# A change to a kernel

A Trainium2 kernel in Tile. Each change is traced through the code before it is run; then its result is given, and at the end why.

## The inputs

From the reference program:

~~~python
kernel_name = 'mk_xattn_seq_d2_seqx_r2_c9be3d'
~~~

The reference program's inputs, by name, type and shape:

~~~text
x: float32 [8, 100, 512]
ctx_1024: float32 [8, 722, 512]
L0_xattn_wq: float32 [512, 512]
L0_xattn_bq: float32 [512]
L0_xattn_wk: float32 [512, 512]
L0_xattn_bk: float32 [512]
L0_xattn_wv: float32 [512, 512]
L0_xattn_bv: float32 [512]
L0_xattn_wo: float32 [512, 512]
L0_xattn_bo: float32 [512]
L0_xattn_ln1_g: float32 [512]
L0_xattn_ln1_b: float32 [512]
L0_xattn_ln2_g: float32 [512]
L0_xattn_ln2_b: float32 [512]
L0_xattn_w1: float32 [512, 2048]
L0_xattn_b1: float32 [2048]
L0_xattn_w2: float32 [2048, 512]
L0_xattn_b2: float32 [512]
L1_xattn_Wq: float32 [512, 1024]
L1_xattn_Wk: float32 [512, 1024]
L1_xattn_Wv: float32 [512, 1024]
L1_xattn_Wfc: float32 [1024, 512]
L1_xattn_gamma: float32 [512]
L1_xattn_beta: float32 [512]
~~~

## The kernel

This version passes the check below.

~~~python
from contextlib import ExitStack
import concourse.bass as bass
import concourse.tile as tile
from concourse import mybir
from concourse._compat import with_exitstack
from concourse.masks import make_identity
F32 = mybir.dt.float32
F16 = mybir.dt.float16
I32 = mybir.dt.int32
AF = mybir.ActivationFunctionType
ALU = mybir.AluOpType
AX = mybir.AxisListType
B, SQ, SK, E, FF = 8, 100, 722, 512, 2048
KC = E // 128
HALF = SK // 2
NCH = 6
ROWS = [128, 128, 128, 128, 128, SK - 640]
SQP = 112
TERMS = ((0, 0), (0, 1), (1, 0))
GROUPS = ((0, 6), (6, 11), (11, 16))
MS = 2.0 ** 15
@with_exitstack
def xattn_kernel(
    ctx: ExitStack, tc: tile.TileContext,
    x, cx, wq, bq, wk, bk, wv, bv, wo, bo, g1, b1ln, g2, b2ln, w1, b1, w2, b2,
    Wq, Wk, Wv, Wfc, gamma, beta, out,
):
    nc = tc.nc
    const = ctx.enter_context(tc.tile_pool(name="const", bufs=1))
    pool = ctx.enter_context(tc.tile_pool(name="work", bufs=2))
    setup = ExitStack()
    sp = setup.enter_context(tc.tile_pool(name="setup", bufs=1))
    dram = ctx.enter_context(tc.tile_pool(name="scratch", bufs=1, space=bass.MemoryType.DRAM))
    ps_s = ctx.enter_context(tc.tile_pool(name="ps_s", bufs=2, space=bass.MemoryType.PSUM))
    ps_o = ctx.enter_context(tc.tile_pool(name="ps_o", bufs=1, space=bass.MemoryType.PSUM))
    ps_m = ctx.enter_context(tc.tile_pool(name="ps_m", bufs=1, space=bass.MemoryType.PSUM))
    ps_p = ctx.enter_context(tc.tile_pool(name="ps_p", bufs=2, space=bass.MemoryType.PSUM))
    ones = const.tile([128, 128], F32, name="ones")
    nc.vector.memset(ones, 1.0)
    ident = const.tile([128, 128], F32, name="ident")
    make_identity(nc, ident)
    ident16 = const.tile([128, 128], F16, name="ident16")
    nc.vector.tensor_copy(ident16, ident)
    mvt = [const.tile([128, NCH, 2], F32, name=f"mv_{i}") for i in range(2)]
    for t in mvt:
        nc.vector.memset(t, 0.0)
    P16 = [const.tile([SQP, 2, 768], F16, name=f"p16_{i}") for i in range(3)]
    PT = [const.tile([128, 12, 128], F16, name=f"pt_{i}") for i in range(4)]
    P32 = [const.tile([128, SK], F32, name=f"p32_{i}") for i in range(2)]
    KSR = [const.tile([128, 4, 768], F16, name=f"ks_{i}") for i in range(4)]
    HL = [const.tile([128, 2 * E], F16, name=f"hl_{i}") for i in range(3)]
    for t in HL:
        nc.vector.memset(t[64:128], 0.0)
    NM = [const.tile([SQ, 98], F16, name=f"nm_{i}") for i in range(2)]
    def clear_padding0():
        for t in NM:
            nc.gpsimd.memset(t, 0.0)
        for t in PT:
            nc.gpsimd.memset(t[:, :, SQ:128], 0.0)
        for t in KSR:
            nc.gpsimd.memset(t[96:98], MS)
            nc.gpsimd.memset(t[:, :, SK:], 0.0)
    def clear_padding1():
        for t in P16:
            nc.gpsimd.memset(t[96:SQP], 0.0)
            nc.gpsimd.memset(t[:, :, SK:768], 0.0)
    counters = {}
    def ring(name, tiles):
        i = counters.get(name, 0)
        counters[name] = i + 1
        return tiles[i % len(tiles)]
    def cols(ap, n, name):
        t = const.tile([128, n], F32, name=name)
        nc.scalar.dma_start(out=t, in_=ap.rearrange("(c p) -> p c", p=128))
        return t
    g1c = cols(g1, KC, "g1c")
    b1lc = cols(b1ln, KC, "b1lc")
    bqc = cols(bq, KC, "bqc")
    bkc = cols(bk, KC, "bkc")
    bvc = cols(bv, KC, "bvc")
    g2c = cols(g2, KC, "g2c")
    b2lc = cols(b2ln, KC, "b2lc")
    b1c = cols(b1, FF // 128, "b1c")
    def psum(shape=(128, 512)):
        return ps_p.tile(list(shape), F32, tag="pp", name="pp")
    def psum_misc():
        return ps_m.tile([128, 512], F32, tag="pm", name="pm")
    def small(n=1, dt=F32, tag="sm"):
        return pool.tile([128, n], dt, tag=f"{tag}{n}", name=f"{tag}{n}", bufs=4)
    def pow2(s, inv, u, k, n):
        t = small(n, I32, "pa")
        nc.vector.tensor_single_scalar(t, u.bitcast(I32), 23, ALU.logical_shift_right)
        t2 = small(n, I32, "pb")
        nc.vector.tensor_scalar(t2, t, 1, None, ALU.add)
        nc.vector.tensor_single_scalar(t, t2, 1, ALU.logical_shift_right)
        nc.vector.tensor_scalar(t2, t, -1, 205 - k, ALU.mult, ALU.add)
        nc.vector.tensor_single_scalar(s.bitcast(I32), t2, 23, ALU.logical_shift_left)
        if inv is not None:
            nc.vector.tensor_scalar(t, t2, -1, 254, ALU.mult, ALU.add)
            nc.vector.tensor_single_scalar(inv.bitcast(I32), t, 23, ALU.logical_shift_left)
    def rsqrt(v, eps, n, p=128, scale=1.0):
        a = small(n, tag="ra")
        nc.vector.tensor_scalar(a[:p], v, eps, None, ALU.add)
        i = small(n, I32, "ri")
        nc.vector.tensor_single_scalar(i[:p], a[:p].bitcast(I32), 1, ALU.logical_shift_right)
        yi = small(n, I32, "ry")
        nc.vector.tensor_scalar(yi[:p], i[:p], -1, 0x5F3759DF, ALU.mult, ALU.add)
        nc.vector.tensor_scalar(a[:p], a[:p], -0.5, None, ALU.mult)
        y = yi.bitcast(F32)
        for it in range(3):
            t = small(n, tag="rt")
            nc.vector.tensor_tensor(t[:p], y[:p], y[:p], ALU.mult)
            nc.vector.tensor_tensor(t[:p], t[:p], a[:p], ALU.mult)
            y2 = small(n, tag="rz")
            nc.vector.scalar_tensor_tensor(y2[:p], t[:p], 1.5, y[:p], ALU.add, ALU.mult)
            y = y2
        if scale != 1.0:
            nc.vector.tensor_scalar(y[:p], y[:p], scale, None, ALU.mult)
        return y
    def colsum(src, n, p=128):
        ps = psum_misc()
        nc.tensor.matmul(out=ps[:, :n], lhsT=ones[:p, :], rhs=src, start=True, stop=True)
        return ps[:, :n]
    def split(hi, lo, src, on_act=False):
        if on_act:
            nc.scalar.copy(hi, src)
        else:
            nc.vector.tensor_copy(hi, src)
        nc.gpsimd.tensor_tensor(lo, src, hi, ALU.subtract)
    XS = 4.0
    SC = const.tile([128, 2, 33], F32, name="SC")
    IO, I1, I2, IQ, IK, IV, IF = 0, 1, 9, 17, 21, 25, 29
    def weighted_rows(raw, c):
        acc = nat()[:, : raw.shape[2]]
        nc.vector.tensor_scalar(acc, raw[:, 0, :], c[:, 0:1], None, ALU.mult)
        for kc in range(1, KC):
            nc.vector.scalar_tensor_tensor(acc, raw[:, kc, :], c[:, kc : kc + 1], acc, ALU.mult, ALU.add)
        return acc
    def bias_cols(dst, raw, bcol, add):
        n = raw.shape[2] // 128
        if n == 4:
            ps = psum_misc()
            for oc in range(n):
                for kc in range(KC):
                    nc.tensor.matmul(
                        out=ps[:, oc : oc + 1], lhsT=raw[:, kc, oc * 128 : (oc + 1) * 128], rhs=bcol[:, kc : kc + 1],
                        start=(kc == 0), stop=(kc == KC - 1))
        else:
            acc = weighted_rows(raw, bcol)
            ps = psum_misc()
            for oc in range(n):
                nc.tensor.matmul(
                    out=ps[:, oc : oc + 1], lhsT=acc[:, oc * 128 : (oc + 1) * 128], rhs=ones[:, :1], start=True, stop=True)
        nc.vector.tensor_tensor(dst, ps[:, :n], add, ALU.add)
    sig0 = const.tile([128, 1], F32, name="sig0")
    inv0 = const.tile([128, 3], F32, name="inv0")
    raw0, bias0, w0, bscaled = {}, {}, {}, {}
    def load0(name, w):
        raw0[name] = sp.tile([128, KC, E], F32, tag="raw", name=f"raw_{name}", bufs=3)
        nc.sync.dma_start(out=raw0[name], in_=w.rearrange("(c p) n -> p c n", p=128))
    def bias_of(name, bc):
        bb = const.tile([128, KC], F32, name=f"bias_{name}")
        bias_cols(bb, raw0[name], b1lc, bc)
        bias0[name] = bb
    def weight0(i, name):
        r = raw0[name]
        u = small(8, tag="u0")
        w = pool.tile([128, 2, KC, E], F16, tag="wres", name="wres", bufs=4)
        for kc in range(KC):
            nc.scalar.activation(w[:, 0, kc, :], r[:, kc, :], AF.Square, scale=g1c[:, kc : kc + 1], accum_out=u[:, kc : kc + 1])
        if name == "v":
            nc.vector.memset(u[:, KC:], 0.0)
        else:
            nc.vector.tensor_tensor(u[:, KC:], bias0[name], bias0[name], ALU.mult)
        us = small(2, tag="us")
        nc.vector.tensor_reduce(us, colsum(u, 8).rearrange("p (a c) -> p a c", c=KC), AX.X, ALU.add)
        ut = small(1, tag="ut")
        nc.vector.scalar_tensor_tensor(ut, us[:, 0:1], float(E), us[:, 1:2], ALU.mult, ALU.add)
        nc.vector.tensor_scalar(ut, ut, 2.0, None, ALU.mult)
        s = small(1, tag="s0")
        pow2(s, inv0[:, i : i + 1], ut, 0, 1)
        gs = small(4, tag="gs")
        nc.vector.tensor_scalar(gs, g1c, s, 1.0 / XS, ALU.mult, ALU.mult)
        for kc in range(KC):
            if name == "v":
                split_piece(w[:, 0, kc, :], w[:, 1, kc, :], r[:, kc, :], gs[:, kc : kc + 1])
            else:
                nc.gpsimd.tensor_scalar(r[:, kc, :], r[:, kc, :], gs[:, kc : kc + 1], None, ALU.mult)
                split(w[:, 0, kc, :], w[:, 1, kc, :], r[:, kc, :], True)
        w0[name] = w
        if name != "v":
            bs = const.tile([128, KC], F32, name=f"bs_{name}")
            nc.vector.tensor_scalar(bs, bias0[name], s, None, ALU.mult)
            bscaled[name] = bs
    def split_piece(dst_hi, dst_lo, raw, s):
        nc.scalar.activation(dst_hi, raw, AF.Copy, scale=s)
        nc.vector.scalar_tensor_tensor(dst_lo, raw, s, dst_hi, ALU.mult, ALU.subtract)
    QD0 = dram.tile([E, 2, B * SQ], F16, name="QD0")
    QD1 = dram.tile([2 * E, 2, B * SQ], F16, name="QD1")
    WOS = dram.tile([KC, 128, 2, E], F16, name="WOS")
    W1S = dram.tile([FF // 128, 128, KC, 2, 128], F16, name="W1S")
    W2S = dram.tile([FF // 128, 128, 2, E], F16, name="W2S")
    WQS = dram.tile([8, 128, KC, 2, 128], F16, name="WQS")
    WFS = dram.tile([8, 128, 2, E], F16, name="WFS")
    X1 = dram.tile([B, SQ, E], F32, name="X1")
    X2 = dram.tile([B, SQ, E], F32, name="X2")
    def nat():
        return pool.tile([128, E], F32, tag="nat", name="nat", bufs=4)
    def hlt():
        return ring("hl", HL)
    def xs():
        return more.tile([SQ, E], F32, tag="xs", name="xs", bufs=4)
    def wst():
        return more.tile([128, 1024], F16, tag="wst", name="wst", bufs=4)
    def brow(row):
        t = xs()
        nc.sync.dma_start(out=t, in_=row.partition_broadcast(SQ))
        return t
    ucol = const.tile([128, B], F32, name="ucol")
    ctxT = {}
    def prep0(b):
        def group(g):
            if g == 0:
                ctxT[0, b] = pool.tile([128, 8, 736], F16, tag="ctxT", name="ctxT")
            T = ctxT[0, b]
            mv = mvt[b % 2]
            ts = []
            for c in range(3 * g, 3 * g + 3):
                n = ROWS[c]
                t = nat()
                nc.sync.dma_start(out=t[:n], in_=cx[b, c * 128 : c * 128 + n, :])
                st = small(6, tag="st")
                nc.vector.bn_stats(st[:n], t[:n])
                nc.vector.bn_aggr(mv[:n, c, :], st[:n])
                ts.append(t)
            rs = rsqrt(mv[:, 3 * g : 3 * g + 3, 1], 1e-5, 3, scale=XS)
            for j, c in enumerate(range(3 * g, 3 * g + 3)):
                n, t = ROWS[c], ts[j]
                nc.vector.tensor_scalar(t[:n], t[:n], mv[:n, c, 0:1], rs[:n, j : j + 1], ALU.subtract, ALU.mult)
                h = hlt()
                split(h[:n, :E], h[:n, E:], t[:n], True)
                m = (n + 15) // 16 * 16
                nc.sync.dma_start_transpose(T[:, :, c * 128 : c * 128 + m], h[:m])
            if g == 1:
                m2 = small(6, tag="m2")
                nc.vector.tensor_tensor(m2, mv[:, :, 0], mv[:, :, 0], ALU.mult)
                nc.vector.tensor_tensor(m2, m2, mv[:, :, 1], ALU.add)
                nc.vector.tensor_reduce(ucol[:, b : b + 1], m2, AX.X, ALU.max)
        return [(2.0, lambda g=g: group(g)) for g in range(2)]
    sc1 = const.tile([128, B], F32, name="sc1")
    isc1 = const.tile([128, B], F32, name="isc1")
    def ctx_scales():
        ps = colsum(ucol, B)
        u = small(B)
        nc.vector.tensor_scalar(u, ps, float(E), None, ALU.mult)
        pow2(sc1, isc1, u, 8, B)
    def prep1(b):
        def chunk(c):
            if c == 0:
                ctxT[1, b] = pool.tile([128, 8, 736], F16, tag="ctxT", name="ctxT")
            T = ctxT[1, b]
            n = ROWS[c]
            t = nat()
            nc.sync.dma_start(out=t[:n], in_=cx[b, c * 128 : c * 128 + n, :])
            h = hlt()
            s = sc1[:n, b : b + 1]
            nc.scalar.activation(h[:n, :E], t[:n], AF.Copy, scale=s)
            nc.vector.scalar_tensor_tensor(h[:n, E:], t[:n], s, h[:n, :E], ALU.mult, ALU.subtract)
            m = (n + 15) // 16 * 16
            nc.sync.dma_start_transpose(T[:, :, c * 128 : c * 128 + m], h[:m])
        return [(0.7, lambda c=c: chunk(c)) for c in range(NCH)]
    Vt, KSt, QSt = {}, {}, {}
    def unit_of(u):
        return (0, u, 0) if u < B else (1, (u - B) // 2, (u - B) % 2)
    w1res = {}
    def proj_v(u):
        L, b, hf = unit_of(u)
        def chunk(c):
            if c == 0:
                Vt[u] = pool.tile([128, NCH, 1056], F16, tag="V", name="V")
                if L == 0:
                    nc.gpsimd.memset(Vt[u].rearrange("p c (h e) -> p c h e", e=66)[:, :, :, 64:65], 1.0)
            hd = 32 if L == 0 else 64
            if L == 0:
                V = Vt[u].rearrange("p c (h e) -> p c h e", e=66)
                hi, lo = V[:, :, :, 32:64], V[:, :, :, 0:32]
            else:
                V = Vt[u][:, :, :1024].rearrange("p c (h t d) -> p c h t d", t=2, d=hd)
                hi, lo = V[:, :, :, 0, :], V[:, :, :, 1, :]
            w = w0["v"] if L == 0 else w1res["v", hf]
            T = ctxT[L, b]
            n = ROWS[c]
            ps = psum()
            for i, (a, w_) in enumerate(TERMS):
                for kc in range(KC):
                    nc.tensor.matmul(
                        out=ps[:n], lhsT=T[:, a * KC + kc, c * 128 : c * 128 + n], rhs=w[:, w_, kc, :],
                        start=(i == 0 and kc == 0), stop=(i == 2 and kc == KC - 1))
            pv = ps[:n].rearrange("p (h d) -> p h d", d=hd)
            nc.scalar.copy(hi[:n, c], pv)
            nc.vector.tensor_tensor(lo[:n, c], pv, hi[:n, c], ALU.subtract)
        return [(2.6, lambda c=c: chunk(c)) for c in range(NCH)]
    def load_q(u, oc=None):
        L, b, hf = unit_of(u)
        if L == 0:
            if u not in QSt:
                QSt[u] = pool.tile([128, 16, SQ], F16, tag="QS", name="QS")
            q = QSt[u]
            src = QD0.rearrange("(g d) t k -> d g t k", d=32)
            hs = slice(0, 16) if oc is None else slice(4 * oc, 4 * oc + 4)
            for r, t in enumerate((0, 0, 1)):
                nc.sync.dma_start(out=q[32 * r : 32 * r + 32, hs], in_=src[:, hs, t, b * SQ : (b + 1) * SQ])
        else:
            q = pool.tile([128, 16, SQ], F16, tag="QS", name="QS").rearrange("p (t h) q -> p t h q", t=2)
            src = QD1.rearrange("(g d) t k -> d g t k", d=64)
            for r in range(2):
                for t in range(2):
                    nc.sync.dma_start(
                        out=q[64 * r : 64 * r + 64, t],
                        in_=src[:, 8 * hf : 8 * hf + 8, t, b * SQ : (b + 1) * SQ])
            QSt[u] = q
    def proj_k(u):
        L, b, hf = unit_of(u)
        kn = {}
        def piece(oc, j):
            w = w0["k"] if L == 0 else w1res["k", hf]
            T = ctxT[L, b]
            if j == 0:
                kn[oc] = pool.tile([128, 2, SK], F16, tag="KN", name="KN", bufs=2)
            K = kn[oc]
            ps = psum()
            sl = slice(j * HALF, (j + 1) * HALF)
            for i, (a, w_) in enumerate(TERMS):
                for kc in range(KC):
                    nc.tensor.matmul(
                        out=ps[:, :HALF], lhsT=w[:, w_, kc, oc * 128 : (oc + 1) * 128], rhs=T[:, a * KC + kc, sl],
                        start=(i == 0 and kc == 0), stop=(i == 2 and kc == KC - 1))
            if L == 0:
                bias = bscaled["k"][:, oc : oc + 1]
                nc.scalar.activation(K[:, 0, sl], ps[:, :HALF], AF.Identity, bias=bias)
                nc.vector.scalar_tensor_tensor(K[:, 1, sl], ps[:, :HALF], bias, K[:, 0, sl], ALU.add, ALU.subtract)
            else:
                nc.scalar.copy(K[:, 0, sl], ps[:, :HALF])
                nc.vector.tensor_tensor(K[:, 1, sl], ps[:, :HALF], K[:, 0, sl], ALU.subtract)
            if j == 1:
                stack(oc)
        def stack(oc):
            K = kn[oc]
            if L == 0:
                KSt[u, oc] = KS = ring("ks", KSR)
                KD = dram.tile([128, 2, SK], F16, tag="KD", name="KD", bufs=4)
                nc.sync.dma_start(out=KD, in_=K)
                src = KD.rearrange("(h d) t k -> d h t k", d=32)
                for r in range(3):
                    nc.sync.dma_start(out=KS[32 * r : 32 * r + 32, :, :SK], in_=src[:, :, r % 2, :])
            else:
                if oc % 2 == 0:
                    KSt[u, oc // 2] = ring("ks", KSR)
                KS = KSt[u, oc // 2]
                for j in range(2):
                    for t in range(2):
                        nc.sync.dma_start(
                            out=KS[64 * t : 64 * t + 64, 2 * (oc % 2) + j, :SK], in_=K[64 * j : 64 * j + 64, t, :])
            if u == 0:
                load_q(u, oc)
            elif oc == 3:
                load_q(u)
        return [(2.0, lambda oc=oc, j=j: piece(oc, j)) for oc in range(4) for j in range(2)]
    sums, Ot, On = {}, {}, {}
    fo = const.tile([128, 2, 8], F32, name="fo")
    sig1 = const.tile([128, 4, B], F32, name="sig1")
    def scores(u, h):
        L, b, hf = unit_of(u)
        S = ps_s.tile([128, 2, 512], F32, tag="S", name="S")
        KS, q = KSt[u, h // 4], QSt[u]
        for j in range(2):
            sl = slice(j * HALF, (j + 1) * HALF)
            if L == 0:
                nc.tensor.matmul(
                    out=S[:SQ, j, :HALF], lhsT=q[:96, h, :], rhs=KS[:96, h % 4, sl], start=True, stop=True)
            else:
                for t in range(2):
                    nc.tensor.matmul(
                        out=S[:SQ, j, :HALF], lhsT=q[:, t, h, :], rhs=KS[:, h % 4, sl], start=(t == 0), stop=(t == 1))
        nm = small(1, tag="nm")
        nc.vector.tensor_reduce(nm[:SQ], S[:SQ, :, :HALF], AX.XY, ALU.max, negate=True)
        return S, nm
    def negated(nm):
        nz = ring("nm", NM)
        nc.vector.tensor_scalar(nz[:, 96:97], nm[:SQ], 1.0 / MS, None, ALU.mult)
        nc.vector.scalar_tensor_tensor(nz[:, 97:98], nm[:SQ], 1.0 / MS, nz[:, 96:97], ALU.mult, ALU.subtract)
        return nz
    def front0(u, h, nz):
        KS, q = KSt[u, h // 4], QSt[u]
        T = ps_s.tile([128, 2, 512], F32, tag="S", name="ST")
        nc.tensor.matmul(out=T[:98, 0, 400 : 400 + SQ], lhsT=nz, rhs=ident16[:SQ, :SQ], start=True, stop=True)
        nc.scalar.copy(q[96:98, h, :], T[96:98, 0, 400 : 400 + SQ])
        for c in range(NCH):
            nc.tensor.matmul(
                out=T[:, c // 3, (c % 3) * SQ : (c % 3) * SQ + SQ], lhsT=KS[:98, h % 4, c * 128 : c * 128 + 128],
                rhs=q[:98, h, :], start=True, stop=True)
        P = ring("p32", P32)[:, : 6 * SQ].rearrange("p (c q) -> p c q", q=SQ)
        nc.scalar.activation(
            P.rearrange("p (a c) q -> p a (c q)", a=2), T[:, :, : 3 * SQ], AF.Exp, scale=sig0)
        pt = ring("pt", PT)
        nc.scalar.copy(pt[:, 0:6, :SQ], P)
        nc.gpsimd.tensor_tensor(pt[:, 6:12, :SQ], P, pt[:, 0:6, :SQ], ALU.subtract)
        return pt
    def front1(u, h, S, nm):
        L, b, hf = unit_of(u)
        if h == 0:
            sums[u] = pool.tile([128, 8], F32, tag="sums", name="sums", bufs=3)
        sg = sig1[:SQ, 2 * hf + h // 4, b : b + 1]
        nb = small(1, tag="nb")
        nc.vector.tensor_tensor(nb[:SQ], nm[:SQ], sg, ALU.mult)
        P = ring("p32", P32)[:SQ]
        nc.scalar.activation(
            P.rearrange("p (a k) -> p a k", a=2), S[:SQ, :, :HALF], AF.Exp, bias=nb[:SQ], scale=sg,
            accum_out=sums[u][:SQ, h : h + 1])
        p16 = ring("p16", P16)
        if h % 2 == 0:
            nc.vector.tensor_copy(p16[:SQ, 0, :SK], P)
        else:
            nc.scalar.copy(p16[:SQ, 0, :SK], P)
        nc.gpsimd.tensor_tensor(p16[:SQ, 1, :SK], P, p16[:SQ, 0, :SK], ALU.subtract)
        pt = ring("pt", PT)
        nc.sync.dma_start_transpose(pt[:, :, 0:SQP], p16.rearrange("p t k -> p (t k)"))
        return pt
    def head_back(u, h, pt):
        L, b, hf = unit_of(u)
        g, (h0, h1) = [(g, r) for g, r in enumerate(GROUPS if L == 0 else ((0, 8),)) if r[0] <= h < r[1]][0]
        if h == h0:
            Ot[u, g] = ps_o.tile([128, 512], F32, tag="O", name="O")
        O = Ot[u, g]
        j = h - h0
        if L == 0:
            V = Vt[u].rearrange("p c (h e) -> p c h e", e=66)
            for c in range(NCH):
                n = ROWS[c]
                nc.tensor.matmul(
                    out=O[:, j * 65 : j * 65 + 65], lhsT=pt[:n, c, :], rhs=V[:n, c, h, 0:65],
                    start=(c == 0), stop=False)
                nc.tensor.matmul(
                    out=O[:, j * 65 + 32 : j * 65 + 65], lhsT=pt[:n, 6 + c, :], rhs=V[:n, c, h, 32:65],
                    start=False, stop=(c == NCH - 1))
        else:
            V = Vt[u][:, :, :1024].rearrange("p c (h t d) -> p c h t d", t=2, d=64)
            for c in range(NCH):
                n = ROWS[c]
                for i, (a, t) in enumerate(TERMS):
                    nc.tensor.matmul(
                        out=O[:, j * 64 : j * 64 + 64], lhsT=pt[:n, 6 * a + c, :], rhs=V[:n, c, h, t, :],
                        start=(c == 0 and i == 0), stop=(c == NCH - 1 and i == 2))
        if h == h1 - 1:
            finish_o(u, g, h0, h1)
    def finish_o(u, g, h0, h1):
        L, b, hf = unit_of(u)
        rc = small(8, tag="rc")
        if g == 0:
            On[u] = pool.tile([SQ, E], F32, tag="On", name="On", bufs=1)
        if L == 0:
            n = h1 - h0
            O = Ot[u, g][:SQ, : n * 65].rearrange("p (h e) -> p h e", e=65)
            nc.vector.reciprocal(rc[:SQ, :n], O[:, :, 64])
            o = On[u][:, h0 * 32 : h1 * 32].rearrange("p (h d) -> p h d", d=32)
            nc.vector.tensor_reduce(o, O[:, :, 0:64].rearrange("p h (t d) -> p h d t", t=2), AX.X, ALU.add)
            nc.vector.tensor_tensor(o, o, rc[:SQ, :n].unsqueeze(2).to_broadcast([SQ, n, 32]), ALU.mult)
        else:
            nc.vector.reciprocal(rc[:SQ], sums[u][:SQ])
            nc.vector.tensor_tensor(rc[:SQ], rc[:SQ], fo[:SQ, hf], ALU.mult)
            nc.vector.tensor_tensor(
                On[u].rearrange("p (h d) -> p h d", d=64), Ot[u, g][:SQ].rearrange("p (h d) -> p h d", d=64),
                rc[:SQ].unsqueeze(2).to_broadcast([SQ, 8, 64]), ALU.mult)
    def to_T(src, dst, s=None):
        o = hlt()[:SQP]
        if s is None:
            split(o[:SQ, :E], o[:SQ, E:], src)
        else:
            nc.vector.tensor_scalar(o[:SQ, :E], src, s, None, ALU.mult)
            nc.vector.scalar_tensor_tensor(o[:SQ, E:], src, s, o[:SQ, :E], ALU.mult, ALU.subtract)
        nc.sync.dma_start_transpose(dst, o)
    OTt = {}
    def o_transposed(u):
        OTt[u] = more.tile([128, 8, SQP], F16, tag="OT", name="OT", bufs=2)
        to_T(On[u], OTt[u])
    def project_out(u_list, scr):
        ps = psum()
        n = KC * len(u_list)
        for k in range(n):
            w = wst().rearrange("p (t n) -> p t n", t=2)
            nc.sync.dma_start(out=w, in_=scr[k])
            OT = OTt[u_list[k // KC]]
            for i, (a, w_) in enumerate(TERMS):
                nc.tensor.matmul(
                    out=ps[:SQ], lhsT=OT[:, a * KC + k % KC, :SQ], rhs=w[:, w_, :],
                    start=(k == 0 and i == 0), stop=(k == n - 1 and i == 2))
        return ps
    boB = const.tile([SQ, E], F32, name="boB")
    invo = const.tile([128, 1], F32, name="invo")
    yT, hT, acc, x2T = {}, {}, {}, {}
    def mean_rs(src, eps, scale=1.0):
        st = small(6, tag="st")
        nc.vector.bn_stats(st[:SQ], src)
        mv = small(2, tag="mv")
        nc.vector.bn_aggr(mv[:SQ], st[:SQ])
        return mv, rsqrt(mv[:SQ, 1:2], eps, 1, SQ, scale)
    def post0(b):
        def fn():
            xb = xs()
            nc.sync.dma_start(out=xb, in_=x[b])
            nc.gpsimd.tensor_tensor(xb, xb, boB, ALU.add)
            ps = project_out([b], WOS)
            x1 = xs()
            nc.vector.scalar_tensor_tensor(x1, ps[:SQ], invo[:SQ], xb, ALU.mult, ALU.add)
            nc.sync.dma_start(out=X1[b], in_=x1)
        return [(0.1, lambda: o_transposed(b)), (2.0, lambda: None), (2.8, fn)]
    b1p = const.tile([128, FF // 128], F32, name="b1p")
    inv1 = const.tile([128, 8], F32, name="inv1")
    shb = const.tile([128, 8], F32, name="shb")
    ish = const.tile([128, 1], F32, name="ish")
    inv2 = const.tile([128, 1], F32, name="inv2")
    invf = const.tile([128, 1], F32, name="invf")
    def pairT(t, i):
        return t[:, i, :].rearrange("p (b q) -> p b q", b=2)[:, :, :SQ]
    def ffn(p):
        def norm(j):
            b = 2 * p + j
            acc[b] = a0 = xs()
            nc.sync.dma_start(out=a0, in_=X1[b])
            mv, rs = mean_rs(a0, 1e-5, XS)
            y = xs()
            nc.vector.tensor_scalar(y, a0, mv[:SQ, 0:1], rs[:SQ], ALU.subtract, ALU.mult)
            if j == 0:
                yT[p] = more.tile([128, 8, 2 * SQP], F16, tag="yT", name="yT", bufs=1)
            to_T(y, yT[p][:, :, j * SQP : (j + 1) * SQP])
            nc.gpsimd.tensor_tensor(a0, a0, brow(b2), ALU.add)
        hp = {}
        def up(f):
            if f % 4 == 0:
                hp[0] = more.tile([128, 4, 2 * SQ], F32, tag="big", name="h", bufs=3)
            w = wst().rearrange("p (c t n) -> p c t n", c=KC, t=2)
            nc.sync.dma_start(out=w, in_=W1S[f])
            ps = psum()
            for i, (a, w_) in enumerate(TERMS):
                for kc in range(KC):
                    nc.tensor.matmul(
                        out=ps[:, : 2 * SQ].rearrange("p (b q) -> p b q", b=2), lhsT=w[:, kc, w_, :],
                        rhs=pairT(yT[p], a * KC + kc), start=(i == 0 and kc == 0), stop=(i == 2 and kc == KC - 1))
            nc.vector.tensor_scalar(
                hp[0][:, f % 4, :], ps[:, : 2 * SQ], inv1[:, f // 2 : f // 2 + 1], b1p[:, f : f + 1], ALU.mult, ALU.add)
        def act(k):
            h = hp[0]
            nc.scalar.activation(h, h, AF.Gelu)
            hT[p] = more.tile([128, 4, 2, 2 * SQ], F16, tag="big", name="hT", bufs=3)
            for g in range(2):
                sl = slice(2 * g, 2 * g + 2)
                s = shb[:, 2 * k + g : 2 * k + g + 1]
                hi, lo = hT[p][:, sl, 0, :], hT[p][:, sl, 1, :]
                nc.vector.tensor_scalar(hi, h[:, sl, :], s, None, ALU.mult)
                nc.vector.scalar_tensor_tensor(lo, h[:, sl, :], s, hi, ALU.mult, ALU.subtract)
        def down(k):
            pd = [psum(), psum()]
            for f in range(4):
                w = wst().rearrange("p (t n) -> p t n", t=2)
                nc.sync.dma_start(out=w, in_=W2S[4 * k + f])
                for j in range(2):
                    for i, (a, w_) in enumerate(TERMS):
                        nc.tensor.matmul(
                            out=pd[j][:SQ], lhsT=hT[p][:, f, a, j * SQ : (j + 1) * SQ], rhs=w[:, w_, :],
                            start=(f == 0 and i == 0), stop=(f == 3 and i == 2))
            for j in range(2):
                b = 2 * p + j
                nc.vector.scalar_tensor_tensor(acc[b], pd[j][:SQ], inv2[:SQ], acc[b], ALU.mult, ALU.add)
                if k == 3:
                    residual(b, j)
        def residual(b, j):
            x2 = acc[b]
            nc.sync.dma_start(out=X2[b], in_=x2)
            sq = small(1, tag="sq")
            nc.scalar.activation(hlt()[:SQ, :E], x2, AF.Square, accum_out=sq[:SQ])
            u = small(1, tag="u")
            nc.vector.tensor_copy(u, colsum(sq[:SQ], 1, SQ))
            s = small(1, tag="sx")
            inv = small(1, tag="isx")
            pow2(s, inv, u, 8, 1)
            nc.vector.tensor_tensor(
                sig1[:, :, b], inv.to_broadcast([128, 4]), SC[:, 1, IQ : IQ + 4], ALU.mult)
            nc.vector.tensor_scalar(sig1[:, :, b], sig1[:, :, b], 0.125, None, ALU.mult)
            if j == 0:
                x2T[p] = more.tile([128, 8, 2 * SQP], F16, tag="yT", name="x2T", bufs=1)
            to_T(x2, x2T[p][:, :, j * SQP : (j + 1) * SQP], s[:SQ])
        def query(oc):
            w = wst().rearrange("p (c t n) -> p c t n", c=KC, t=2)
            nc.sync.dma_start(out=w, in_=WQS[oc])
            ps = psum()
            for i, (a, w_) in enumerate(TERMS):
                for kc in range(KC):
                    nc.tensor.matmul(
                        out=ps[:, : 2 * SQ].rearrange("p (b q) -> p b q", b=2), lhsT=w[:, kc, w_, :],
                        rhs=pairT(x2T[p], a * KC + kc), start=(i == 0 and kc == 0), stop=(i == 2 and kc == KC - 1))
            qn = more.tile([128, 2, 2 * SQ], F16, tag="QN", name="QN")
            nc.scalar.copy(qn[:, 0, :], ps[:, : 2 * SQ])
            nc.vector.tensor_tensor(qn[:, 1, :], ps[:, : 2 * SQ], qn[:, 0, :], ALU.subtract)
            nc.sync.dma_start(
                out=QD1[oc * 128 : (oc + 1) * 128, :, 2 * p * SQ : (2 * p + 2) * SQ], in_=qn)
        fs = [(0.5, lambda j=j: norm(j)) for j in range(2)]
        for k in range(4):
            fs += [(1.1, lambda f=f: up(f)) for f in range(4 * k, 4 * k + 4)]
            fs.append((0.1, lambda k=k: act(k)))
            fs.append((5.2, lambda k=k: down(k)))
        qs = [(1.1, lambda oc=oc: query(oc)) for oc in range(8)]
        return fs + qs
    def post1(b):
        def fn():
            xb = xs()
            nc.sync.dma_start(out=xb, in_=X2[b])
            ps = project_out([B + 2 * b, B + 2 * b + 1], WFS)
            s = small(1, tag="sx")
            nc.vector.tensor_tensor(s, isc1[:, b : b + 1], invf, ALU.mult)
            y = xs()
            nc.vector.scalar_tensor_tensor(y, ps[:SQ], s[:SQ], xb, ALU.mult, ALU.add)
            mv, rs = mean_rs(y, 1e-6)
            nc.vector.tensor_scalar(y, y, mv[:SQ, 0:1], rs[:SQ], ALU.subtract, ALU.mult)
            nc.gpsimd.tensor_tensor(y, y, brow(gamma), ALU.mult)
            nc.gpsimd.tensor_tensor(y, y, brow(beta), ALU.add)
            nc.sync.dma_start(out=out[b], in_=y)
        return [(5.3, fn)]
    usum = const.tile([128, 8], F32, name="usum")
    def block(w, kind, i, col, g=None, extra=None, scr=None, dst=None):
        st = {}
        def load():
            if kind == "rows":
                st["raw"] = more.tile([128, 2, E], F32, tag="big", name="raw", bufs=3)
                src = w[i * 256 : (i + 1) * 256, :]
            else:
                st["raw"] = more.tile([128, KC, 256], F32, tag="big", name="raw", bufs=3)
                src = w[:, i * 256 : (i + 1) * 256]
            nc.sync.dma_start(out=st["raw"], in_=src.rearrange("(c p) n -> p c n", p=128))
        def norm():
            raw = st["raw"]
            st["u"] = u = small(4, tag="ub")
            if dst is not None:
                if i % 2 == 0:
                    w1res[dst] = pool.tile([128, 2, KC, E], F16, tag="wres", name="wres", bufs=4)
                st["o"] = w1res[dst][:, :, :, (i % 2) * 256 : (i % 2) * 256 + 256]
                to = [st["o"][:, 0, kc, :] for kc in range(KC)]
            else:
                st["o"] = more.tile([128, 2, 1024], F16, tag="big", name="whl", bufs=3)
                to = [st["o"][:, kc // 2, (kc % 2) * 256 : (kc % 2) * 256 + 256] for kc in range(KC)]
            if g is None and dst is None:
                nc.scalar.activation(
                    st["o"][:, 0, :], raw.rearrange("p c n -> p (c n)"), AF.Square, accum_out=u[:, 0:1])
            else:
                for kc in range(KC):
                    sc = {} if g is None else dict(scale=g[:, kc : kc + 1])
                    nc.scalar.activation(to[kc], raw[:, kc, :], AF.Square, accum_out=u[:, kc : kc + 1], **sc)
        def scale():
            n = 1 if g is None and dst is None else KC
            ut = small(1, tag="ut")
            nc.vector.tensor_reduce(ut, colsum(st["u"][:, :n], n), AX.X, ALU.add)
            pow2(SC[:, 0, col : col + 1], SC[:, 1, col : col + 1], ut, 7, 1)
            if extra is not None:
                extra(st["raw"], ut)
            s = SC[:, 0, col : col + 1]
            if g is None:
                st["s"] = [s] * KC
            else:
                gs = small(4, tag="gs")
                nc.vector.tensor_scalar(gs, g, s, None, ALU.mult)
                st["s"] = [gs[:, kc : kc + 1] for kc in range(KC)]
        def piece(k):
            raw, o = st["raw"], st["o"]
            if kind == "rows":
                v = o.rearrange("p c (t n) -> p c t n", t=2)
                split_piece(v[:, k, 0, :], v[:, k, 1, :], raw[:, k, :], st["s"][k])
                return
            for kc in (2 * k, 2 * k + 1):
                if dst is not None:
                    split_piece(o[:, 0, kc, :], o[:, 1, kc, :], raw[:, kc, :], st["s"][kc])
                else:
                    v = o.rearrange("p f (c t n) -> p f c t n", c=KC, t=2)
                    split_piece(v[:, :, kc, 0, :], v[:, :, kc, 1, :],
                                raw[:, kc, :].rearrange("p (f n) -> p f n", n=128), st["s"][kc])
        def save():
            at = scr[2 * i : 2 * i + 2]
            nc.sync.dma_start(
                out=at.rearrange("f p a b -> p f (a b)") if kind == "rows"
                else at.rearrange("f p a b c -> p f (a b c)"), in_=st["o"])
        l = [(0.8, load), (0.8, norm), (0.4, scale)] + [(0.7, lambda k=k: piece(k)) for k in range(2)]
        return l + ([] if dst is not None else [(0.4, save)])
    def wo_block():
        raw = raw0["o"]
        u = small(4, tag="ub")
        for kc in range(KC):
            nc.scalar.activation(hlt()[:, :E], raw[:, kc, :], AF.Square, accum_out=u[:, kc : kc + 1])
        ut = small(1, tag="ut")
        nc.vector.tensor_reduce(ut, colsum(u, KC), AX.X, ALU.add)
        pow2(SC[:, 0, IO : IO + 1], SC[:, 1, IO : IO + 1], ut, 7, 1)
        nc.vector.tensor_tensor(invo, SC[:, 1, IO : IO + 1], inv0[:, 2:3], ALU.mult)
        a = weighted_rows(raw, bias0["v"])
        ps = psum_misc()
        nc.tensor.matmul(out=ps[:SQ], lhsT=ones[:, :SQ], rhs=a, start=True, stop=True)
        t = pool.tile([128, E], F32, tag="nat", name="nat", bufs=4)
        nc.sync.dma_start(out=t[:SQ], in_=bo.partition_broadcast(SQ))
        nc.vector.tensor_tensor(boB, ps[:SQ], t[:SQ], ALU.add)
        for kc in range(KC):
            h = hlt()
            split_piece(h[:, :E], h[:, E:], raw[:, kc, :], SC[:, 0, IO : IO + 1])
            nc.sync.dma_start(out=WOS[kc], in_=h.rearrange("p (t n) -> p t n", t=2))
    def jobs_w1():
        def one(c):
            def extra(raw, ut):
                nc.vector.tensor_copy(usum[:, c : c + 1], ut)
                bias_cols(b1p[:, 2 * c : 2 * c + 2], raw, b2lc, b1c[:, 2 * c : 2 * c + 2])
            return block(w1, "cols", c, I1 + c, g=g2c, extra=extra, scr=W1S)
        def scales():
            nc.vector.tensor_scalar(inv1, SC[:, 1, I1 : I1 + 8], 1.0 / XS, None, ALU.mult)
            bb = small(16, tag="bsq")
            nc.vector.tensor_tensor(bb, b1p, b1p, ALU.mult)
            ub = small(1, tag="u")
            nc.vector.tensor_reduce(ub, colsum(bb, 16), AX.X, ALU.add)
            u = small(1, tag="ut")
            nc.vector.tensor_reduce(u, usum, AX.X, ALU.add)
            uh = small(1, tag="uh")
            nc.vector.scalar_tensor_tensor(uh, u, float(E), ub, ALU.mult, ALU.add)
            nc.vector.tensor_scalar(uh, uh, 2.0, None, ALU.mult)
            pow2(shb[:, 0:1], ish, uh, 0, 1)
        return sum((one(c) for c in range(8)), []) + [(0.3, scales)]
    def jobs_w2():
        def scales():
            m = small(1, tag="sx")
            nc.vector.tensor_reduce(m, SC[:, 0, I2 : I2 + 8], AX.X, ALU.min)
            nc.vector.tensor_tensor(m, m, shb[:, 0:1], ALU.mult)
            nc.vector.tensor_scalar(shb, SC[:, 1, I2 : I2 + 8], m, None, ALU.mult)
            nc.vector.tensor_reduce(m, SC[:, 1, I2 : I2 + 8], AX.X, ALU.max)
            nc.vector.tensor_tensor(inv2, m, ish, ALU.mult)
        return sum((block(w2, "rows", r, I2 + r, scr=W2S) for r in range(8)), []) + [(0.3, scales)]
    def jobs_wq1():
        return sum((block(Wq, "cols", c, IQ + c, scr=WQS) for c in range(4)), [])
    def jobs_wfc():
        def scales():
            s, i = small(4, tag="sf"), small(4, tag="if")
            m = small(1, tag="sx")
            nc.vector.tensor_tensor(s, SC[:, 0, IV : IV + 4], SC[:, 0, IF : IF + 4], ALU.mult)
            nc.vector.tensor_tensor(i, SC[:, 1, IV : IV + 4], SC[:, 1, IF : IF + 4], ALU.mult)
            nc.vector.tensor_reduce(m, s, AX.X, ALU.min)
            nc.vector.tensor_reduce(invf, i, AX.X, ALU.max)
            nc.vector.tensor_scalar(i, i, m, None, ALU.mult)
            nc.vector.tensor_copy(
                fo.rearrange("p a (c d) -> p (a c) d", d=4), i.unsqueeze(2).to_broadcast([128, 4, 4]))
        return sum((block(Wfc, "rows", r, IF + r, scr=WFS) for r in range(4)), []) + [(0.3, scales)]
    def jobs_kv(hf):
        l = []
        for n, w, col in (("v", Wv, IV), ("k", Wk, IK)):
            for i in (2 * hf, 2 * hf + 1):
                l += block(w, "cols", i, col + i, dst=(n, hf))
        return l
    def sig1_finish(b):
        def fn():
            sg = sig1[:, :, b]
            nc.vector.tensor_scalar(sg, sg, isc1[:, b : b + 1], None, ALU.mult)
            nc.vector.tensor_tensor(sg, sg, SC[:, 1, IK : IK + 4], ALU.mult)
        return [(0.1, fn)]
    xT = {}
    def queries0_in(p, j, dst=None):
        if j == 0:
            xT[p] = dst or more.tile([128, 8, 2 * SQP], F16, tag="yT", name="xT", bufs=1)
        t = nat()[:SQ]
        nc.sync.dma_start(out=t, in_=x[2 * p + j])
        mv, rs = mean_rs(t, 1e-5, XS)
        nc.vector.tensor_scalar(t, t, mv[:SQ, 0:1], rs[:SQ], ALU.subtract, ALU.mult)
        to_T(t, xT[p][:, :, j * SQP : (j + 1) * SQP])
    def queries0(p, oc, pl=None):
        ps = psum()
        for i, (a, w_) in enumerate(TERMS):
            for kc in range(KC):
                nc.tensor.matmul(
                    out=ps[:, : 2 * SQ].rearrange("p (b q) -> p b q", b=2),
                    lhsT=w0["q"][:, w_, kc, oc * 128 : (oc + 1) * 128], rhs=pairT(xT[p], a * KC + kc),
                    start=(i == 0 and kc == 0), stop=(i == 2 and kc == KC - 1))
        bias = bscaled["q"][:, oc : oc + 1]
        qn = (pl or more).tile([128, 2, 2 * SQ], F16, tag="QN", name="QN", bufs=2)
        nc.scalar.activation(qn[:, 0], ps[:, : 2 * SQ], AF.Identity, bias=bias)
        nc.vector.scalar_tensor_tensor(qn[:, 1], ps[:, : 2 * SQ], bias, qn[:, 0], ALU.add, ALU.subtract)
        nc.sync.dma_start(out=QD0[oc * 128 : (oc + 1) * 128, :, 2 * p * SQ : (2 * p + 2) * SQ], in_=qn)
    def queries0_all(p):
        return ([(0.5, lambda j=j: queries0_in(p, j)) for j in range(2)],
                [(1.0, lambda oc=oc: queries0(p, oc)) for oc in range(4)])
    def merge(lists):
        items = []
        for li, (lo, l) in enumerate(lists):
            tot = sum(c for c, _ in l) or 1.0
            a = 0.0
            for c, f in l:
                items.append((lo + (1.0 - lo) * a / tot, li, lo, c, f))
                a += c
        items.sort(key=lambda t: (t[0], t[1]))
        return [(lo, c, f) for _, _, lo, c, f in items]
    def run(l):
        for _, f in l:
            f()
    load0("v", wv)
    p0 = prep0(0)
    run(p0[:1])
    weight0(2, "v")
    load0("k", wk)
    run(p0[1:])
    xT0 = sp.tile([128, 8, 2 * SQP], F16, name="xT0")
    for j in range(2):
        queries0_in(0, j, xT0)
    load0("q", wq)
    v0, k0 = proj_v(0), proj_k(0)
    run(v0[:2])
    bias_of("k", bkc)
    weight0(1, "k")
    run(v0[2:4])
    bias_of("q", bqc)
    weight0(0, "q")
    nc.vector.tensor_tensor(sig0, inv0[:, 0:1], inv0[:, 1:2], ALU.mult)
    nc.vector.tensor_scalar(sig0, sig0, 32.0 ** -0.5, None, ALU.mult)
    run(v0[4:])
    clear_padding0()
    first = []
    for oc in range(4):
        first += [k0[2 * oc], (1.0, lambda oc=oc: queries0(0, oc, sp)), k0[2 * oc + 1]]
    run(first[:3])
    bias_of("v", bvc)
    load0("o", wo)
    run(prep0(1))
    more = None
    def open_more():
        nonlocal more
        setup.close()
        more = ctx.enter_context(tc.tile_pool(name="more", bufs=2, reuse_waits="tile"))
    NU = 3 * B
    fill = {u: [] for u in range(NU)}
    start = {}
    def after(u, frac, l):
        start[u, len(fill[u])] = frac
        fill[u].append(l)
    for u in range(NU):
        if u + 1 < NU:
            fill[u].append(proj_v(u + 1) + proj_k(u + 1))
        if u < 3:
            qi, qo = queries0_all(u + 1)
            after(u, 0.6, qi)
            after(u + 1, 0.1, qo)
        if u + 2 < B:
            fill[u].append(prep0(u + 2))
        elif u + 2 < NU and (u + 2 - B) % 2 == 0:
            pre = [(0.3, ctx_scales)] if u + 2 == B else []
            fill[u].append(pre + prep1((u + 2 - B) // 2))
    def after_heads(u, l):
        after(u, 0.4 if u >= B else 0.25, l)
    for b in range(B):
        after_heads(b + 1, post0(b))
        after_heads(B + 2 * b + 1, [(0.1, lambda b=b: o_transposed(B + 2 * b))])
        if b < B - 1:
            after_heads(B + 2 * b + 2, [(0.1, lambda b=b: o_transposed(B + 2 * b + 1))] + post1(b))
    side = {u: [] for u in range(NU)}
    w1j, w2j = jobs_w1(), jobs_w2()
    def spread(l, lo, hi):
        n = hi - lo
        for i in range(n):
            side[lo + i] += l[len(l) * i // n : len(l) * (i + 1) // n]
    spread(w1j + w2j + jobs_wq1() + jobs_kv(0), 1, 7)
    side[7] += jobs_kv(1)
    side[8] += jobs_wfc()
    for p, (a, e) in enumerate(((5, 8), (8, 12), (12, 16), (16, 20))):
        fs = ffn(p)
        k = e - a
        cut = [len(fs) * i // k for i in range(k + 1)]
        for i in range(k):
            side[a + i] += fs[cut[i] : cut[i + 1]]
        side[e - 1] += sig1_finish(2 * p) + sig1_finish(2 * p + 1)
    def lowered(c, f):
        def g():
            with tc.high_priority(offset=-300):
                f()
        return (c, g)
    for u in range(NU):
        after(u, 0.85 if u == 0 else 0.0, [lowered(c, f) for c, f in side[u]] if u < 4 else side[u])
    LAG = 2
    stages = []
    pending = []
    def step(u=None, h=None):
        with tc.high_priority(offset=80):
            new = None
            if u is not None:
                S, nm = scores(u, h)
                new = (u, h, S, negated(nm) if u < B else nm)
            if stages:
                v, g, S_, nm_ = stages.pop(0)
                pending.append((v, g, front0(v, g, nm_) if v < B else front1(v, g, S_, nm_)))
            if new:
                stages.append(new)
    for u in range(NU):
        nh = 16 if u < B else 8
        fl = merge([(start.get((u, i), 0.0), f) for i, f in enumerate(fill[u])])
        tot = sum(c for _, c, _ in fl) or 1.0
        done, k = 0.0, 0
        for h in range(nh):
            step(u, h)
            if u < B and h == nh - 1:
                step()
            if u == 6 and h == 0:
                clear_padding1()
            if u == 0 and h < 9:
                first[3 + h][1]()
                if h == 4:
                    wo_block()
                if h == 8:
                    open_more()
            while k < len(fl) and done < tot * (h + 1) / nh and fl[k][0] * nh < h + 1:
                done += fl[k][1]
                fl[k][2]()
                k += 1
                if len(pending) > LAG:
                    head_back(*pending.pop(0))
            if len(pending) > LAG:
                head_back(*pending.pop(0))
        run([t[1:] for t in fl[k:]])
    step()
    while pending:
        head_back(*pending.pop(0))
    o_transposed(NU - 1)
    run(post1(B - 1))
_INS = ['x', 'ctx_1024', 'L0_xattn_wq', 'L0_xattn_bq', 'L0_xattn_wk', 'L0_xattn_bk', 'L0_xattn_wv', 'L0_xattn_bv',
        'L0_xattn_wo', 'L0_xattn_bo', 'L0_xattn_ln1_g', 'L0_xattn_ln1_b', 'L0_xattn_ln2_g', 'L0_xattn_ln2_b',
        'L0_xattn_w1', 'L0_xattn_b1', 'L0_xattn_w2', 'L0_xattn_b2', 'L1_xattn_Wq', 'L1_xattn_Wk', 'L1_xattn_Wv',
        'L1_xattn_Wfc', 'L1_xattn_gamma', 'L1_xattn_beta']
TC_KW = dict(schedule_with_timeline_sim=True)
_OUTS = [((8, 100, 512), 'float32')]
def kernel(**inputs):
    import numpy as _np
    import concourse.bacc as _bacc
    import concourse.tile as _tile
    from concourse import mybir as _mybir
    from concourse.bass_utils import run_bass_kernel_spmd as _run
    nc = _bacc.Bacc("TRN2", target_bir_lowering=False, num_devices=1)
    arrays, args = {}, []
    for name in _INS:
        a = _np.ascontiguousarray(inputs[name])
        arrays[f"in_{name}_dram"] = a
        args.append(nc.dram_tensor(f"in_{name}_dram", a.shape, _mybir.dt.from_np(a.dtype), kind="ExternalInput").ap())
    for i, (shape, dtype) in enumerate(_OUTS):
        dt = _mybir.dt.from_np(_np.dtype(dtype))
        args.append(nc.dram_tensor(f"out_{i}_dram", shape, dt, kind="ExternalOutput").ap())
    with _tile.TileContext(nc, **TC_KW) as tc:
        xattn_kernel(tc, *args)
    r = _run(nc, [arrays], core_ids=[0])
    got = tuple(r.results[0][f"out_{i}_dram"] for i in range(len(_OUTS)))
    return got[0]
~~~

## The check

Each version is built for the chip and then run in the instruction-level simulator with its race detector on. The run must end, and the outputs must be finite and agree with the reference within bounds. A version can fail by a data race, a semaphore race, a deadlock, NaN or inf, wrong values, a read of memory that it has not written, or a refusal by the build. The simulator fills memory that was never written with NaN and refuses most reads of bytes that still belong to an earlier tile. Tile gives a tile its slot at its first write; tiles of one tag take their slots in the order in which the code first writes them, while other ready work may be reordered; a deadlock over slots is found when the kernel is built.

## Change 1, to the kernel above

~~~diff
--- before.py
+++ after.py
@@ -58,7 +58,7 @@
         for t in PT:
             nc.gpsimd.memset(t[:, :, SQ:128], 0.0)
         for t in KSR:
-            nc.gpsimd.memset(t[96:98], MS)
+            nc.vector.memset(t[96:98], MS)
             nc.gpsimd.memset(t[:, :, SK:], 0.0)
     def clear_padding1():
         for t in P16:
@@ -69,18 +69,14 @@
         i = counters.get(name, 0)
         counters[name] = i + 1
         return tiles[i % len(tiles)]
-    def cols(ap, n, name):
+    def cols(ap, n, name, q=None):
         t = const.tile([128, n], F32, name=name)
-        nc.scalar.dma_start(out=t, in_=ap.rearrange("(c p) -> p c", p=128))
+        (q or nc.scalar).dma_start(out=t, in_=ap.rearrange("(c p) -> p c", p=128))
         return t
     g1c = cols(g1, KC, "g1c")
     b1lc = cols(b1ln, KC, "b1lc")
+    bkc = cols(bk, KC, "bkc")
     bqc = cols(bq, KC, "bqc")
-    bkc = cols(bk, KC, "bkc")
-    bvc = cols(bv, KC, "bvc")
-    g2c = cols(g2, KC, "g2c")
-    b2lc = cols(b2ln, KC, "b2lc")
-    b1c = cols(b1, FF // 128, "b1c")
     def psum(shape=(128, 512)):
         return ps_p.tile(list(shape), F32, tag="pp", name="pp")
     def psum_misc():
@@ -182,7 +178,7 @@
         gs = small(4, tag="gs")
         nc.vector.tensor_scalar(gs, g1c, s, 1.0 / XS, ALU.mult, ALU.mult)
         for kc in range(KC):
-            if name == "v":
+            if name != "q":
                 split_piece(w[:, 0, kc, :], w[:, 1, kc, :], r[:, kc, :], gs[:, kc : kc + 1])
             else:
                 nc.gpsimd.tensor_scalar(r[:, kc, :], r[:, kc, :], gs[:, kc : kc + 1], None, ALU.mult)
@@ -799,34 +795,37 @@
     def run(l):
         for _, f in l:
             f()
-    load0("v", wv)
+    load0("k", wk)
     p0 = prep0(0)
     run(p0[:1])
-    weight0(2, "v")
-    load0("k", wk)
+    load0("q", wq)
     run(p0[1:])
     xT0 = sp.tile([128, 8, 2 * SQP], F16, name="xT0")
     for j in range(2):
         queries0_in(0, j, xT0)
-    load0("q", wq)
-    v0, k0 = proj_v(0), proj_k(0)
-    run(v0[:2])
     bias_of("k", bkc)
     weight0(1, "k")
-    run(v0[2:4])
+    load0("v", wv)
+    bvc = cols(bv, KC, "bvc", nc.sync)
+    v0, k0 = proj_v(0), proj_k(0)
+    run(k0[:2])
     bias_of("q", bqc)
     weight0(0, "q")
     nc.vector.tensor_tensor(sig0, inv0[:, 0:1], inv0[:, 1:2], ALU.mult)
     nc.vector.tensor_scalar(sig0, sig0, 32.0 ** -0.5, None, ALU.mult)
-    run(v0[4:])
     clear_padding0()
-    first = []
-    for oc in range(4):
-        first += [k0[2 * oc], (1.0, lambda oc=oc: queries0(0, oc, sp)), k0[2 * oc + 1]]
-    run(first[:3])
+    weight0(2, "v")
+    queries0(0, 0, sp)
+    run(prep0(1))
     bias_of("v", bvc)
     load0("o", wo)
-    run(prep0(1))
+    g2c = cols(g2, KC, "g2c", nc.sync)
+    b2lc = cols(b2ln, KC, "b2lc", nc.sync)
+    b1c = cols(b1, FF // 128, "b1c", nc.sync)
+    first = {0: v0[:2], 1: v0[2:4], 2: v0[4:]}
+    for oc in range(1, 4):
+        first[3 * oc - 3] = first.get(3 * oc - 3, []) + k0[2 * oc : 2 * oc + 2]
+        first[3 * oc - 3].append((1.0, lambda oc=oc: queries0(0, oc, sp)))
     more = None
     def open_more():
         nonlocal more
@@ -906,7 +905,7 @@
             if u == 6 and h == 0:
                 clear_padding1()
             if u == 0 and h < 9:
-                first[3 + h][1]()
+                run(first.get(h, []))
                 if h == 4:
                     wo_block()
                 if h == 8:
~~~

### Trace

**Step 1. The hunks.**
- `clear_padding0`: the `t[96:98]` memset of the four `KSR` tiles moves from gpsimd to vector.
- `cols` gains a queue argument. `bkc` now loads before `bqc`; `bvc`, `g2c`, `b2lc` and `b1c` leave the top.
- `weight0`: "k" now takes `split_piece` instead of scaling `raw` in place; only "q" keeps the in-place scaling.
- Prologue: the loads become k, q, v, o (tag `raw`, 3 slots), and the `wres` tiles come k, q, v. `run(k0[:2])` now precedes `weight0(0, "q")`, and `queries0(0, 0, sp)` comes later still. `first` becomes a dict.
- Main loop: `first[3 + h][1]()` becomes `run(first.get(h, []))`.

**Step 2. The vector memset.** Are the operand and the overlap sound? It writes F16 in SBUF from partition 96, 2 partitions by 4 x 768 elements, value 2^15, which fp16 holds. The next line, `nc.gpsimd.memset(t[:, :, SK:], 0.0)`, overlaps it in rows 96:98, columns 722:768. That is a write after a write on a tracked tile, so Tile places the semaphore. Because `clear_padding0` now follows `run(k0[:2])`, `KSR[0]` may already hold `KS[32 * r : 32 * r + 32, :, :SK]`. Those are rows 0 to 95, columns below 722, which neither memset touches.

**Step 3. The late columns.** Who reads `bvc`, `g2c`, `b2lc` and `b1c`? `bvc` is assigned before `bias_of("v", bvc)`. The other three are read by `jobs_w1`, called after the prologue, where closures see the assigned names. Each `cols` call has its own name in `const`, and `nc.sync` takes a plain load. Closed.

**Step 4. `weight0` for "k".** `bias_of("k", bkc)` runs first and reads unscaled `raw0["k"]`. `split_piece` then writes hi as `raw * gs` in fp16 and lo as `raw * gs - hi`, which are the values the old path gave. `gs[:, kc : kc + 1]` is a per-partition scale for ACT and a pointer scalar for DVE, and name "v" already sends the same shapes there. For "q", `bias_of("q", bqc)` still precedes the in-place scaling.

**Step 5. The `raw` slots.** Three slots go to k, q and v; "o" is the fourth and needs one back. `raw0["k"]` is last read in `weight0(1, "k")`, which is before `load0("o", wo)` in the code. `raw0["v"]` is last read by `bias_of("v", bvc)`, also before it. No wait here depends on later work.

**Step 6. The `wres` slots.** There are four slots; w0 k, q and v take three, and `w1res["v", 0]` takes the last. Could `w1res["k", 0]` in unit 6 be held by w0["k"], whose last reader is `proj_k(7)`, also in unit 6? Slots come from a free pool, and w0["q"] is last read by `queries0(3, oc)` in `fill[3]`. A slot is therefore free by unit 6, and the order k, q, v does not alter that count.

**Step 7. `first`, by hand.** `first[0]` is `v0[:2]`, `k0[2:4]`, `queries0(0, 1)`; `first[1]` is `v0[2:4]`; `first[2]` is `v0[4:]`; `first[3]` is `k0[4:6]`, `queries0(0, 2)`; `first[6]` is `k0[6:8]`, `queries0(0, 3)`. Heads 4, 8 and 12 need `KSt[0, 1]`, `KSt[0, 2]` and `KSt[0, 3]`, issued at h = 0, 3 and 6. Those keys exist in time. The first `head_back` comes with three pending heads, at h = 3, after all six V chunks. K and V are therefore in place.

**Step 8. Who writes the queries before they are read?** The tail of `piece` is `if j == 1: stack(oc)`, and `stack` ends with `if u == 0: load_q(u, oc)`. For L = 0, `load_q` issues
`nc.sync.dma_start(out=q[32 * r : 32 * r + 32, hs], in_=src[:, hs, t, b * SQ : (b + 1) * SQ])`,
where `src` is a view of `QD0`. For oc = 0, `hs` is heads 0 to 3, which is `QD0` rows 0 to 127, columns 0 to 99.

The only writer of those rows for b = 0 is `queries0(0, 0)`, with `out=QD0[oc * 128 : (oc + 1) * 128, :, 2 * p * SQ : (2 * p + 2) * SQ]`. The before version ran `k0[2 * oc]`, then `queries0(0, oc, sp)`, then `k0[2 * oc + 1]`, so the write preceded the `stack` that reads it.

The new prologue executes `run(k0[:2])`, both pieces of oc = 0, and so `load_q(0, 0)`, before `bias_of("q", bqc)`, `weight0(0, "q")` and `queries0(0, 0, sp)`. When the three loads (r = 0, 1, 2) are traced, no write of any part of `QD0` has been traced.

**Step 9. Could Tile restore the order?** Dependencies come from the access history in the order of the code. The read comes first and has no producer to wait for. The later write to `QD0` is a write after a read, so it is ordered behind the load rather than before it. Nothing loads these heads again: `load_q(0, ...)` is called once per oc. The fault is certain on every schedule.

**Step 10. The other three oc values.** `first[3 * oc - 3]` receives `k0[2 * oc : 2 * oc + 2]` first and then `append((1.0, lambda ... queries0(0, oc, sp)))`. So `stack(1)` at h = 0, `stack(2)` at h = 3 and `stack(3)` at h = 6 each read `QD0` rows 128 to 255, 256 to 383 and 384 to 511 ahead of their writers. All sixteen heads of unit 0 load unwritten DRAM. Units 1 to 7 load whole batches at oc == 3; for unit 1, whose columns 100 to 199 come from the same `queries0(0, oc)` calls, that load lies in `fill[0]`, later in the unit.

**Step 11. Weighing.** Steps 2 to 6 give no fault. Steps 8 to 10 give one that occurs on every schedule and is met in the prologue: the query loads take `QD0` bytes that nothing has written. The memory holds NaN there, so NaN scores would follow, but the unwritten read comes first. A refusal by the builder over a tile read before its first write is possible but not shown by the printed lines. The forecast is a failure by a read of unwritten memory, first at `load_q(0, 0)`.

Verdict before the run: it reads memory that it has not written, or goes out of bounds (chance of passing: 3 in 100).

### Result

The version produced NaN or inf.

~~~text
NonfiniteError: QD0_123 has 12800 nan elements, 100%
~~~

## Trying a fix

Steps 8 to 10 found it. `QD0_123` is likely the scratch tile `QD0`; 12800 is 32 x 4 x 100, the elements of one `load_q(0, oc)` DMA, and 100% means none were written. Loading from `queries0` mends all four oc while keeping the early projections.

~~~diff
--- before.py
+++ after.py
@@ -358,7 +358,5 @@
                         nc.sync.dma_start(
                             out=KS[64 * t : 64 * t + 64, 2 * (oc % 2) + j, :SK], in_=K[64 * j : 64 * j + 64, t, :])
-            if u == 0:
-                load_q(u, oc)
-            elif oc == 3:
+            if u > 0 and oc == 3:
                 load_q(u)
         return [(2.0, lambda oc=oc, j=j: piece(oc, j)) for oc in range(4) for j in range(2)]
@@ -780,4 +778,6 @@
         nc.vector.scalar_tensor_tensor(qn[:, 1], ps[:, : 2 * SQ], bias, qn[:, 0], ALU.add, ALU.subtract)
         nc.sync.dma_start(out=QD0[oc * 128 : (oc + 1) * 128, :, 2 * p * SQ : (2 * p + 2) * SQ], in_=qn)
+        if p == 0:
+            load_q(0, oc)
     def queries0_all(p):
         return ([(0.5, lambda j=j: queries0_in(p, j)) for j in range(2)],
~~~

Each load for unit 0 now follows the store of its 128 `QD0` rows, so Tile orders it behind that write. Queries arrive in the prologue and at h = 0, 3 and 6, before heads 0, 4, 8 and 12. No tile is added, and `QSt[0]` still precedes `QSt[1]`. A hidden slot deadlock is the remaining risk; the hand count of `raw` and `wres` shows none. Chance of passing: 88 in 100.

The patched version passed the check.

The pass confirms that unit 0's query loads now follow the stores that feed them. This cures the fault at its place and orders only that real dependency; no part of the change is given up. The two hunks were tested only together, and the patched version was not run on a chip. Another place to mend is the code order: `queries0(0, oc, sp)` between `k0[2 * oc]` and `k0[2 * oc + 1]`, as in the original. For oc = 0 it also needs `weight0(0, "q")` ahead of `k0[1]`, so part of the early projection would be given up. The trace counts only the slots of `raw` and `wres`; no count of `ctxT` is printed, so for that tag the absence of a slot deadlock rests on the pass.

## Why change 1 failed

The deciding rule comes from Tile's tracking in code order: a read traced before its write gets no dependency on it, and the later write can only be ordered behind the read. Before the change, `queries0(0, oc, sp)` stood ahead of the piece that calls `stack`. A chip would be harmed too (not run): every head of unit 0 would use whatever bytes `QD0` held.

The trace in hindsight. The cause was the real one: step 8 decided it, and step 10 rightly extended it to oc 1 to 3. The verdict named the class of unwritten reads, while the result was NaN; the message reports the NaN in `QD0` itself, the source of the copy, so the two are one event. The open doubt in step 11, "A refusal by the builder", is settled: the kernel was built and ran. The pass of the patched version, which keeps the order of the change's K projections, bears out that the rest of the change brings no fault that the check can see.

To carry over. When calls are reordered, check every tile that each helper reads or writes, in the calls nested in it too: here the second piece of a K projection also loaded queries from a DRAM scratch, so the call that writes that scratch must stay ahead of that load in the code.
